# A change to a kernel

A Trainium2 kernel in raw Bass. Each change is traced through the code before it is run; then its result is given, and at the end why.

## The inputs

From the reference program:

~~~python
kernel_name = 'mk_adaln_d2_jaxref_r8_f3b044'
~~~

The reference program's inputs, by name, type and shape:

~~~text
L0_attn_x: float32 [32, 256, 128]
L0_attn_W_qkv: float32 [384, 128]
L0_attn_b_qkv: float32 [384]
L0_attn_W_out: float32 [128, 128]
L0_attn_b_out: float32 [128]
L0_ffn_Wr: float32 [128, 8]
L0_ffn_W1: float32 [8, 128, 512]
L0_ffn_W2: float32 [8, 512, 128]
L0_c: float32 [32, 128]
L0_wmod: float32 [128, 768]
L1_attn_ln_scale: float32 [128]
L1_attn_ln_bias: float32 [128]
L1_attn_wq: float32 [128, 128]
L1_attn_wk: float32 [128, 128]
L1_attn_wv: float32 [128, 128]
L1_ffn_rms_w: float32 [128]
L1_ffn_gate_w: float32 [8, 128]
L1_ffn_W1: float32 [8, 128, 512]
L1_ffn_b1: float32 [8, 512]
L1_ffn_W2: float32 [8, 512, 128]
L1_ffn_b2: float32 [8, 128]
L1_c: float32 [32, 128]
L1_wmod: float32 [128, 768]
~~~

## The kernel

This version passes the check below. Parts that the changes do not touch are left out, as marked.

~~~python
# ... lines 1 to 3 stand in the diff
F32 = mybir.dt.float32
BF16 = mybir.dt.bfloat16
I32 = mybir.dt.int32
ACT = mybir.ActivationFunctionType
ALU = mybir.AluOpType
AX = mybir.AxisListType
P = 128
B, S, D = 32, 256, 128
NT = S // P
# ... lines 13 to 17 left out
E, F = 8, 512
FC = F // P
VW, HW = 32, 16
VROW = 2 * (HH * VW + HW)
TOK = 256
TAIL = E
PADS = E + TAIL
TOKEN, REV, W0, W1 = range(D, D + 4)
W = D + 4
BASE, GATE, WX = W, W + D, W + 2 * D
WIDTH = {0: W, 1: WX}
REGION = B * S + TOK
SLOTS = {0: (2 * B * S + E * (TOK - 1)) // TOK, 1: (B * S + E * (TOK - 1)) // TOK}
SLOTS = {l: n + n % 2 for l, n in SLOTS.items()}
# ... lines 32 to 50 left out
        self.handle, self.per = handle, per
    def after(self, b, n=None):
        return 2 * self.per + b * self.per + (self.per if n is None else n)
class Transfers:
# ... lines 55 to 58 left out
    def start(self, eng):
        for h in self.handles:
            for x in h if isinstance(h, list) else [h]:
                eng.sem_inc(x, self.step * self.begun)
    def of(self, k):
        return self.step * (k + 1 + self.begun)
class Chain:
    def __init__(self, eng, handle):
        self.eng, self.handle, self.base, self.n = eng, handle, 0, 0
        self.meanwhile = None
    def link(self, ins):
        self.mark(ins)
        self.settle()
    def mark(self, ins):
        ins.then_inc(self.handle, 1)
        self.n += 1
    def settle(self):
        if self.meanwhile:
            work, self.meanwhile = self.meanwhile, None
            work()
        self.eng.wait_ge(self.handle, self.base + self.n)
    def settle_apart(self):
        self.settle()
        self.apart()
    def apart(self):
        self.eng.sem_inc(self.handle, 1)
        self.n += 1
    def loop(self, i, per):
        self.base, self.n, self.entry, self.per = self.n_before + i * per, 0, self.n_before, per
    def before(self):
        self.n_before = self.base + self.n
    def done(self, times):
        assert self.n == self.per, (self.n, self.per)
        self.base, self.n = self.entry + times * self.per, 0
def build(nc, a, out):
    with ExitStack() as ctx:
        def sb(name, shape, dt=F32):
            return ctx.enter_context(nc.sbuf_tensor(name, shape, dt))
        def sem(name):
            return ctx.enter_context(nc.semaphore(name))
# ... lines 99 to 103 left out
        gathered = [dram(f"gathered{l}", (E * REGION + TAIL * TOK, WIDTH[l])) for l in range(2)]
        expert_out = [dram("expert_out0", (CHOICES[0] * B * S + PADS * TOK, D)), out.rearrange("b s d -> (b s) d")]
# ... lines 106 to 115 left out
        region_row = sb("region_row", [P, E])
        tile_iota = sb("tile_iota", [P, SLOTS[0], E + 1])
# ... lines 118 to 134 left out
        w1 = sb("w1", [P, E, F])
        w2 = sb("w2", [P, E, FC, D])
        b1 = sb("b1", [P, E, FC])
        b2 = sb("b2", [P, E, D])
        X = [sb(f"X{u}", [P, NT, D]) for u in range(2)]
# ... lines 140 to 181 left out
        run = sb("run", [P, E])
        run_i = sb("run_i", [P, E], I32)
        cnt_i = sb("cnt_i", [P, E], I32)
        n_tiles = sb("n_tiles", [P, E])
        tile_base = sb("tile_base", [P, E + 1])
        reached = sb("reached", [P, SLOTS[0], E + 1])
        tile_tab = sb("tile_tab", [P, 4, SLOTS[0]])
        tile_e = sb("tile_e", [P, SLOTS[0]], I32)
        tile_row = sb("tile_row", [P, SLOTS[0]], I32)
        tile_rev = sb("tile_rev", [P, SLOTS[0]])
# ... lines 192 to 198 left out
        xtT = [sb(f"xtT{u}", [P, TOK]) for u in range(2)]
        hid = [sb(f"hid{u}", [P, FC, TOK]) for u in range(2)]
# ... lines 201 to 203 left out
        Bp = [ctx.enter_context(nc.psum_tensor(f"B{n}", [P, 2, NT, S], F32)) for n in range(2)]
# ... lines 205 to 209 left out
        loads = [
# ... lines 211 to 213 left out
            (rev_iota[:, :, :], a["rev_iota"]), (region_row[:, :], a["region_row"]),
            (tile_iota[:, :, :], a["tile_iota"]),
# ... lines 216 to 223 left out
        loaded, ready, modp, moded, mod_out = (sem(n) for n in
            ("setup_loaded", "setup_ready", "setup_products", "setup_modulation", "mod_rows_written"))
        stack_zero, stack_loaded = sem("setup_stack_zeroed"), sem("setup_stack_loaded")
        gates_out = sem("gate_rows_written")
        set_act, set_dve = sem("setup_act_order"), sem("setup_dve_order")
        with nc.Block() as block:
            @block.sync
            def _(sp):
                for dst, src in loads:
                    sp.dma_start(dst, src).then_inc(loaded, 16)
                sp.wait_ge(stack_zero, 2)
                for dst, src in stack_rows:
                    sp.dma_start(dst, src).then_inc(stack_loaded, 16)
# ... lines 237 to 266 left out
            def _(dve):
# ... lines 268 to 274 left out
                for u in range(2):
                    ch.mark(dve.memset(slots_of(vals[u])[:, :, :, :, HD], 1.0))
                ch.mark(dve.memset(ones_row[:, :], 1.0))
                ch.mark(dve.memset(eps_col[:, 0:1], EPS))
                ch.mark(dve.memset(eps_col[:, 1:2], EPS_IN))
                ch.mark(dve.memset(ones_col[:, :, :], 1.0))
                ch.mark(dve.memset(h3[:, :, :, :], 0.0))
                ch.mark(dve.memset(sel[:, :, :], 0.0))
                dve.wait_ge(loaded, 16 * len(loads))
                ch.mark(dve.tensor_copy(run[:, :], region_row[:, :]))
                ch.mark(dve.tensor_tensor(wq[:, :, :], wq[:, :, :], scale_row[:, :, :], ALU.mult))
                ch.mark(dve.tensor_tensor(qs_bias[:, :], qk_bias[:, 0:1], q_scale[:, 0:1], ALU.mult))
                dve.wait_ge(set_act, 1)
                ch.link(dve.tensor_scalar(silu[:, :, :], silu[:, :, :], 1.0, None, ALU.add))
                ch.link(dve.reciprocal(silu[:, :, :], silu[:, :, :]))
                dve.tensor_tensor(silu[:, :, :], silu[:, :, :], cT[:, :, :], ALU.mult).then_inc(ready, 1)
                for l in range(2):
# ... lines 292 to 296 left out
                    ch.mark(dve.tensor_copy(m[:, :, :].rearrange("p j b -> p (j b)"), M0[:, 0:6 * B]))
                    ch.mark(dve.tensor_copy(mod_sb[:, 0:512], am))
                    ch.link(dve.tensor_copy(mod_sb[:, 512:768], A[1][0:B, 0, :]))
                    n = 0
                    for j in (CA, CB):
                        dve.tensor_scalar(m[:, j, :], m[:, j, :], 1.0, None, ALU.add).then_inc(moded, 1)
                        dve.tensor_scalar(mod_sb[:, j * D:(j + 1) * D], mod_sb[:, j * D:(j + 1) * D], 1.0, None,
                                          ALU.add).then_inc(moded, 1)
                    for j in (GA, GB):
                        for g, t in ((m[:, j, :], qk[:, 0, 0:B]), (mod_sb[:, j * D:(j + 1) * D], qk[0:B, 1, 0:D])):
                            ch.link(dve.tensor_scalar(t, g, 0.0, 2.0, ALU.is_ge, ALU.mult))
                            ch.link(dve.tensor_scalar(t, t, -1.0, None, ALU.add))
                            ch.link(dve.scalar_tensor_tensor(out=g, in0=g, scalar=-1.0, in1=g, op0=ALU.mult, op1=ALU.max))
                            dve.scalar_tensor_tensor(out=g, in0=g, scalar=0.25, in1=t, op0=ALU.max, op1=ALU.mult)\
                                .then_inc(moded, 1)
                dve.wait_ge(modp, 3)
                ch.link(dve.tensor_tensor(out_bias[:, :], M1[:, 0:1], vo_bias[:, 1:2], ALU.add))
                dve.wait_ge(moded, 16)
                ch.link(dve.tensor_scalar(gob[:, :], modT[0][:, GA, :], out_bias[:, 0:1], None, ALU.mult))
# ... lines 316 to 330 left out
def attention(nc, l, g):
    (X, XR, X1, st, mv, rs, xn, hT, rem, parts, stack, vals, mx, mneg, mrow, probs, heads, rsum, On, OnT, yT,
     st2, mv2, rs2, shift, shift2, xn2, front_rows, back_rows, xb, qs_bias, h2, h3, h2T, eps_col, lg, rt, r1, sel, slot_in, token_ids, run) = (g[n] for n in (
        "X XR X1 st mv rs xn hT rem parts stack vals mx mneg mrow probs heads rsum On OnT yT "
        "st2 mv2 rs2 shift shift2 xn2 front_rows back_rows xb qs_bias h2 h3 h2T eps_col lg rt r1 sel slot_in token_ids run").split())
    A, Bp, M0, M1, M0b, ident, ident_b, slope_ident, dist = (g[n] for n in
        "A Bp M0 M1 M0b ident ident_b slope_ident dist".split())
    wq, wk, wv, wo, qk_bias, q_scale, modT, gob, gate_w, ln_cols = (g[n] for n in
        "wq wk wv wo qk_bias q_scale modT gob gate_w ln_cols".split())
    before_tri, ones_b, rev_iota, mod_rows, gathered, x_view, region_row = (g[n] for n in
        "before_tri ones_b rev_iota mod_rows gathered x_view region_row".split())
# ... lines 342 to 347 stand in the diff
        return nc.alloc_semaphore(f"L{l}_{name}")
    def signal(name, per):
        return Signal(sem(name), per)
# ... lines 351 to 356 stand in the diff
    front_in = transfers("front_in", 4)
    back_in = transfers("back_in", 1 if l else 2)
    x2_out = transfers("x2_out", 1)
    x2_in = transfers("x2_in", 1)
    ga_in = transfers("ga_in", 1)
    stack_in = Transfers([[sem(f"stack_in{u}{h}") for h in range(2)] for u in range(2)], len(PRODUCTS))
    m_in = Transfers([[sem(f"m_in{u}{h}") for h in range(2)] for u in range(2)], 1)
# ... lines 364 to 382 left out
    qk_high, qk_rem, qk_mid, split = signals("qk_high", "qk_rem", "qk_mid", "split")
    if l == 1:
        h3_ready = signal("h3_ready", 1)
        x2_ready, h_rows, base_ready, h_stats, h_rsqrt, rms_stats, rms_rsqrt, wv_ready = signals(
            "x2_ready", "h_rows", "base_ready", "h_stats", "h_rsqrt", "rms_stats", "rms_rsqrt", "wv_ready")
    dve_order, act_order, pool_order = sem("dve_order"), sem("act_order"), sem("pool_order")
    def start(eng, *sigs):
        for s in sigs:
            eng.sem_inc(s.handle, 2 * s.per)
    with nc.Block() as block:
        @block.sync
        def _(sp):
            def rows_of(view, b):
                return view[bass.ds(b, 1)].rearrange("o p t d -> (o p) t d")
            def mod_of(layer, b, first, n):
                return mod_rows[layer][bass.ds(b, 1), first * D:(first + n) * D]\
                    .rearrange("o (j d) -> o j d", j=n).broadcast_to([P, n, D])
            def load_front(b, k, u):
                if l == 0:
                    sp.wait_ge(xn_ready.handle, xn_ready.after(b - 2))
                    sp.dma_start(X[u][:, :, :], rows_of(x_view[0], b)).then_inc(x_in[u], 16)
                else:
                    sp.wait_ge(h_rows.handle, h_rows.after(b - 2))
                    sp.wait_ge(x2_out[u], x2_out.of(k - 1))
                    sp.dma_start(X[u][:, :, :], rows_of(x_view[1], b)).then_inc(x_in[u], 16)
                    for c in range(2):
                        sp.dma_start(Y[u][:, c, :, :], rows_of(y_view[c], b)).then_inc(front_in[u], 16)
                    sp.dma_start(front_rows[u][:, 0:2, :], mod_of(1, b, SA, 2)).then_inc(front_in[u], 16)
                    sp.dma_start(gb_row[u][:, :, :], mod_of(0, b, GB, 1)).then_inc(front_in[u], 16)
            def load_back(b, k, u):
                sp.wait_ge(h2_ready.handle, h2_ready.after(b - 2))
                if l == 0:
                    sp.dma_start(XR[u][:, :, :], rows_of(x_view[0], b)).then_inc(back_in[u], 16)
                sp.dma_start(back_rows[u][:, 1:3, :], mod_of(l, b, SB, 2)).then_inc(back_in[u], 16)
            def store_x2(b, k, u):
                sp.wait_ge(x2_ready.handle, x2_ready.after(b))
                sp.dma_start(rows_of(x_view[2], b), X[u][:, :, :]).then_inc(x2_out[u], 16)
# ... lines 420 to 423 left out
            def load_ga(b, k, u):
                sp.wait_ge(wv_ready.handle, wv_ready.after(b - 2))
                sp.dma_start(ga_rows[u][:, :], gate_rows[bass.ds(b, 1), :].broadcast_to([P, 2 * D])).then_inc(ga_in[u], 16)
            def stack_up(b, k, u, half):
                if half == 0:
                    sp.wait_ge(split.handle, split.after(b))
                sp.wait_ge(b_scores.handle, b_scores.after(b - 2, 4 * half + 4))
                for r, (pq, pk) in enumerate(PRODUCTS):
                    src = parts[u][:, :, :, :].rearrange("p q r s -> p (q r) s")
                    sp.dma_start(stack[u][HD * r:HD * r + HD, HH * half:HH * half + HH, :, :],
                                 src[64 * half:64 * half + 64, pq:4 + pk:3 + pk - pq, :])\
                        .then_inc(stack_in[u][half], 16)
            def stack_max(b, k, u, half):
                sp.wait_ge(mT_read.handle, mT_read.after(b, half + 1))
                sp.dma_start(stack[u][MROW:MROW + 2, HH * half:HH * half + HH, 0, :], mrow[half][:, :])\
                    .then_inc(m_in[u][half], 16)
            def load_gate(b, k, u, q, v):
                scattered_before(sp, q, v)
                sp.dma_start(h3[:, v, :, GATE:WX], mod_rows[1][bass.ds(b, 1), GB * D:(GB + 1) * D]
                             .rearrange("o (j d) -> o j d", j=1).broadcast_to([P, NT, D])).then_inc(gate_in[v], 16)
# ... lines 444 to 457 stand in the diff
                    stack_max(*at(-1), 1)
                if l and at(2):
                    store_x2(*at(2))
                    load_ga(*at(2))
                if at(-1):
                    load_back(*at(-1))
                if at(3) and l == 0:
                    load_front(*at(3))
                if at(1):
                    stack_up(*at(1), 0)
                if at(-2):
                    if l:
                        load_gate(*held(at, -2))
                    else:
# ... lines 472 to 484 stand in the diff
        @block.gpsimd
        def _(pool):
            start(pool, split, h2_ready, *([wv_ready, x2_ready] if l else []))
            ch = Chain(pool, pool_order)
            def low_part(b, k, u):
                pool.wait_ge(qk_mid.handle, qk_mid.after(b))
                pool.tensor_tensor(parts[u][:, :, 2, :], rem[:, :, :], parts[u][:, :, 1, :], ALU.subtract)\
                    .then_inc(split.handle, 1)
            def add_experts(b, k, u):
# ... lines 494 to 496 left out
                ch.link(pool.tensor_tensor(y[:, 0, :, :], y[:, 0, :, :], y[:, 1, :, :], ALU.add))
                ch.link(pool.tensor_tensor(y[:, 0, :, :], y[:, 0, :, :], gb_row[u][:, :, :].broadcast_to([P, NT, D]), ALU.mult))
                pool.tensor_tensor(X[u][:, :, :], X[u][:, :, :], y[:, 0, :, :], ALU.add).then_inc(x2_ready.handle, 1)
            def gate_values(b, k, u):
                pool.wait_ge(ga_in[u], ga_in.of(k))
                pool.wait_ge(v_proj.handle, v_proj.after(b - 2))
                pool.tensor_tensor(wv_ga[u][:, :], wv_id[:, :], ga_rows[u][:, :], ALU.mult).then_inc(wv_ready.handle, 1)
            def modulate(b, k, u, q, v):
# ... lines 505 to 507 left out
                ch.link(pool.tensor_tensor(h2[:, v, :, 0:D], xn2[:, :, :],
                                           back_rows[u][:, CB - GA:CB - GA + 1, :].broadcast_to([P, NT, D]), ALU.mult))
                pool.tensor_tensor(h2[:, v, :, 0:D], h2[:, v, :, 0:D],
                                   back_rows[u][:, SB - GA:SB - GA + 1, :].broadcast_to([P, NT, D]), ALU.add)\
                    .then_inc(h2_ready.handle, 1)
            def scatter(b, k, u, q, v):
# ... lines 514 to 517 left out
                for c in range(n_choice):
                    for t in range(NT):
                        place = slot_in[v // GROUP][:, c, u * NT + t:u * NT + t + 1]
                        pool.indirect_dma_start(gathered[l], bass.IndirectOffsetOnAxis(ap=place, axis=0),
# ... lines 522 to 537 left out
        def _(act):
            start(act, xn2_ready, h_rows if l else xn_ready, rsqrt, h_ready, v_ready, onT_read, y_read, rsqrt2, h2T_read, w_exp, mT_read, b_exp, o_read, qk_high, qk_mid)
# ... lines 540 to 543 left out
            def rsqrt_of(b, var, dst, ready, sig, eps=eps_col[:, 0:1]):
                act.wait_ge(ready.handle, ready.after(b))
                ch.link(act.activation(dst, var, ACT.Ln, bias=eps))
                act.activation(dst, dst, ACT.Exp, scale=-0.5).then_inc(sig.handle, 1)
            def first_rsqrt(b, k, u):
                rsqrt_of(b, mv[u][:, :, 1], rs[u][:, :], stats, rsqrt)
            def inner_rsqrt(b, k, u):
                rsqrt_of(b, mv[u][:, :, 1], rs[u][:, :], h_stats, h_rsqrt, eps_col[:, 1:2])
# ... lines 552 to 555 left out
            def normed(x, scale, dst, sig, bias=None):
                for t in range(NT):
                    if bias is None:
                        ins = act.activation(dst[:, t, :], x[:, t, :], ACT.Copy, scale=scale[:, t:t + 1])
                    else:
                        ins = act.activation(dst[:, t, :], x[:, t, :], ACT.Identity, bias=bias[:, t:t + 1],
                                             scale=scale[:, t:t + 1])
                    if t < NT - 1:
                        ch.mark(ins)
                ins.then_inc(sig.handle, 1)
            def first_norm(b, k, u):
                act.wait_ge(shifted.handle, shifted.after(b))
                act.wait_ge(xn_T.handle, xn_T.after(b - 2))
                normed(X[u], rs[u], xn[u], h_rows if l else xn_ready, shift[u])
# ... lines 570 to 576 left out
            def first_h(b, k, u):
                act.wait_ge(xn_T.handle, xn_T.after(b))
                act.wait_ge(v_proj.handle, v_proj.after(b - 2))
                act.activation(hT[u][:, :], M0[:, 0:S], ACT.Identity,
                               bias=ln_cols[:, 1:2] if l else mod[:, SA, bass.ds(b, 1)],
                               scale=ln_cols[:, 0:1] if l else mod[:, CA, bass.ds(b, 1)]).then_inc(h_ready.handle, 1)
            def high_part(b, k, u):
# ... lines 584 to 586 left out
                src, dst = Bp[0][:, 0, :, :], parts[u][:, :, 0, :]
                if l:
                    ins = act.activation(dst, src, ACT.Copy)
                else:
                    ch.mark(act.activation(dst[:, 0, :], src[:, 0, :], ACT.Identity, bias=qs_bias[:, 0:1]))
                    ins = act.activation(dst[:, 1, :], src[:, 1, :], ACT.Identity, bias=qk_bias[:, 1:2])
# ... lines 593 to 620 left out
            def read_y(b, k, u):
                act.wait_ge(y_proj.handle, y_proj.after(b))
                act.activation(yT[:, :], M0[:, S:2 * S], ACT.Identity, bias=gob[:, bass.ds(b, 1)],
                               scale=mod[:, GA, bass.ds(b, 1)]).then_inc(y_read.handle, 1)
# ... lines 625 to 630 left out
            def weights(b, k, u):
# ... lines 632 to 636 left out
            def tick(at):
# ... lines 638 to 668 left out
                if group_done(at, -4):
                    weights(*at(-4))
# ... lines 671 to 683 left out
        def _(dve):
            start(dve, stats, shifted, shifted2, x1_ready, stats2, logits_read, slots_ready, pos_read,
                  sel_ready, w_den, a_max, o_norm, m_split, qk_rem)
            if l == 1:
                start(dve, xn_ready, h_stats, rms_stats, base_ready)
            ch = Chain(dve, dve_order)
            if l == 1:
                ch.link(dve.tensor_copy(run[:, :], region_row[:, :]))
            def aggregate(st, mv, sig=None):
                ch.settle_apart()
                for t in range(NT):
                    ins = dve.bn_aggr(mv[:, t, :], st[:, t, :])
                    if t < NT - 1 or sig is None:
                        ch.mark(ins)
                ch.settle()
                if sig is not None:
                    ins.then_inc(sig.handle, 1)
            def moments(x, st, mv, sig):
                for t in range(NT):
                    ch.mark(dve.bn_stats(st[:, t, :], x[:, t, :]))
                aggregate(st, mv, sig)
            def normed(x, mv, rs, dst, sig):
                for t in range(NT):
                    ins = dve.tensor_scalar(dst[:, t, :], x[:, t, :], mv[:, t, 0:1], rs[:, t:t + 1],
                                            ALU.subtract, ALU.mult)
                    if t < NT - 1:
                        ch.mark(ins)
                ins.then_inc(sig.handle, 1)
                ch.settle()
            def first_stats(b, k, u):
                dve.wait_ge(x_in[u], x_in.of(k))
                moments(X[u], st, mv[u], stats)
            def shift_of(mv, rs, dst, sig):
                dve.scalar_tensor_tensor(out=dst[:, :], in0=mv[:, :, 0], scalar=-1.0, in1=rs[:, :], op0=ALU.mult,
                                         op1=ALU.mult).then_inc(sig.handle, 1)
# ... lines 719 to 724 left out
            def added_stats(b, k, u):
                dve.wait_ge(x2_ready.handle, x2_ready.after(b))
                moments(X[u], st, mv[u], stats)
            def modulate_rows(b, k, u):
                dve.wait_ge(h_rows.handle, h_rows.after(b))
                ch.link(dve.tensor_tensor(xn[u][:, :, :], xn[u][:, :, :],
                                          front_rows[u][:, CA:CA + 1, :].broadcast_to([P, NT, D]), ALU.mult))
                ch.link(dve.tensor_tensor(xn[u][:, :, :], xn[u][:, :, :],
                                          front_rows[u][:, SA:SA + 1, :].broadcast_to([P, NT, D]), ALU.add))
            def inner_stats(b, k, u):
                moments(xn[u], st, mv[u], h_stats)
# ... lines 736 to 738 left out
            def remainder(b, k, u):
                dve.wait_ge(qk_high.handle, qk_high.after(b))
                dve.wait_ge(split.handle, split.after(b - 1))
                src, high = Bp[0][:, 0, :, :], parts[u][:, :, 0, :]
                if l:
                    ins = dve.tensor_tensor(rem[:, :, :], src, high, ALU.subtract)
                else:
                    ch.mark(dve.scalar_tensor_tensor(out=rem[:, 0, :], in0=src[:, 0, :], scalar=qs_bias[:, 0:1],
                                                     in1=high[:, 0, :], op0=ALU.add, op1=ALU.subtract))
                    ins = dve.scalar_tensor_tensor(out=rem[:, 1, :], in0=src[:, 1, :], scalar=qk_bias[:, 1:2],
                                                   in1=high[:, 1, :], op0=ALU.add, op1=ALU.subtract)
                ins.then_inc(qk_rem.handle, 1)
            def row_max(b, k, u, h):
# ... lines 752 to 754 left out
                dve.tensor_reduce(mx[u][:, h, :], A[h % 2][:, :, :], AX.X, ALU.max).then_inc(a_max.handle, 1)
            def split_max(b, k, u, half):
# ... lines 757 to 759 left out
                ch.link(dve.tensor_scalar(mneg[:, half, :, 0, :], v, -1.0, None, ALU.mult))
                dve.scalar_tensor_tensor(out=mneg[:, half, :, 1, :], in0=v, scalar=-1.0, in1=mneg[:, half, :, 0, :],
                                         op0=ALU.mult, op1=ALU.subtract).then_inc(m_split.handle, 1)
            def normalise(b, k, u, s):
# ... lines 764 to 772 left out
                dve.tensor_tensor(On[u][:, :, HH * s:HH * s + HH, :], o[:, :, :, 0:HD],
                                  rsum[:, :, :].unsqueeze(3).broadcast_to([P, NT, HH, HD]), ALU.mult)\
# ... lines 775 to 777 left out
            def gated_base(b, k, u):
# ... lines 779 to 781 left out
                dve.tensor_tensor(xb[u][:, :, :], XR[u][:, :, :],
                                  M0[:, :].rearrange("p (t n) -> p t n", t=NT)[:, :, D:2 * D], ALU.add)\
                    .then_inc(base_ready.handle, 1)
            def residual(b, k, u, q, v):
                if l:
# ... lines 787 to 789 left out
                    dve.tensor_tensor(x1_of(u, v), On[u][:, :, :, :].rearrange("p t h d -> p t (h d)"), xb[u][:, :, :],
                                      ALU.add).then_inc(x1_ready.handle, 1)
                else:
# ... lines 793 to 795 left out
                    dve.tensor_tensor(X1[u][:, :, :], XR[u][:, :, :], M0[:, 0:S].rearrange("p (t d) -> p t d", t=NT),
                                      ALU.add).then_inc(x1_ready.handle, 1)
# ... lines 798 to 800 left out
            def rms_moments(b, k, u, q, v):
                dve.wait_ge(h2_ready.handle, h2_ready.after(b))
                for t in range(NT):
                    ch.mark(dve.bn_stats(st2[:, t, :], h2[:, v, t, 0:D]))
                aggregate(st2, mv2)
                ch.link(dve.tensor_tensor(mv2[:, :, 0], mv2[:, :, 0], mv2[:, :, 0], ALU.mult))
                dve.tensor_tensor(mv2[:, :, 1], mv2[:, :, 1], mv2[:, :, 0], ALU.add).then_inc(rms_stats.handle, 1)
            def first_of(src, top, eq, cand, idx, dst):
                ch.link(dve.tensor_reduce(top, src, AX.X, ALU.max))
                ch.link(dve.tensor_tensor(eq, src, top.unsqueeze(2).broadcast_to([P, GT, E]), ALU.is_equal))
                ch.link(dve.tensor_tensor(cand, eq, rev_iota[:, :, :], ALU.mult))
                ch.link(dve.tensor_reduce(idx, cand, AX.X, ALU.max))
                ch.link(dve.tensor_tensor(dst, rev_iota[:, :, :], idx.unsqueeze(2).broadcast_to([P, GT, E]),
# ... lines 814 to 820 left out
            def choose_first(b, k, u, q, v):
                row = group_rows(v)
                ch.mark(dve.tensor_scalar(row[:, :, TOKEN], token_ids[:, bass.ds(b - (GROUP - 1), GROUP), :]
                                          .rearrange("p o t -> p (o t)"), 1.0, None, ALU.mult))
                dve.wait_ge(logits_read.handle, logits_read.after(b))
                first_of(lg[:, :, :], r1[:, 0, :], rt[:, 0, :, :], rt[:, 1, :, :], row[:, :, REV], rt[:, 2, :, :])
                if l:
                    dve.wait_ge(pos.handle, pos.after(k - 1))
                    dve.tensor_copy(sel[:, 0:GT, :], rt[:, 2, :, :]).then_inc(sel_ready.handle, 1)
                    dve.tensor_tensor(rt[:, 3, :, :], lg[:, :, :], r1[:, 0, :].unsqueeze(2).broadcast_to([P, GT, E]),
                                      ALU.subtract).then_inc(w_den.handle, 1)
            def choose_second(b, k, u, q, v):
                ch.link(dve.scalar_tensor_tensor(out=rt[:, 3, :, :], in0=rt[:, 2, :, :], scalar=-BIG, in1=lg[:, :, :],
                                                 op0=ALU.mult, op1=ALU.add))
                first_of(rt[:, 3, :, :], r1[:, 2, :], rt[:, 0, :, :], rt[:, 1, :, :], r1[:, 3, :], rt[:, 4, :, :])
                dve.wait_ge(pos.handle, pos.after(k - 1))
                dve.tensor_tensor(sel[:, 0:GT, :], rt[:, 2, :, :], rt[:, 4, :, :], ALU.add).then_inc(sel_ready.handle, 1)
                dve.tensor_tensor(r1[:, 4, :], r1[:, 2, :], r1[:, 0, :], ALU.subtract).then_inc(w_den.handle, 1)
            def weigh_choices(b, k, u, q, v):
                row = group_rows(v)
                dve.wait_ge(w_exp.handle, w_exp.after(k))
                if l:
                    ch.link(dve.tensor_reduce(r1[:, 6, :], rt[:, 4, :, :], AX.X, ALU.add))
                    ch.mark(dve.reciprocal(row[:, :, W0], r1[:, 6, :]))
                else:
                    ch.link(dve.tensor_scalar(r1[:, 6, :], r1[:, 5, :], 1.0, None, ALU.add))
                    ch.link(dve.reciprocal(row[:, :, W0], r1[:, 6, :]))
                    ch.mark(dve.tensor_tensor(row[:, :, W1], r1[:, 5, :], row[:, :, W0], ALU.mult))
            def place(b, k, u, q, v):
                dve.wait_ge(pos.handle, pos.after(k))
                ch.settle()
                ch.link(dve.tensor_tensor(rt[:, 5, :, :], M0[:, PS:PS + GT * E].rearrange("p (t e) -> p t e", t=GT),
                                          run[:, :].unsqueeze(1).broadcast_to([P, GT, E]), ALU.add))
                dve.tensor_tensor(run[:, :], run[:, :], M0[:, PS + GT * E:PS + GT * E + E], ALU.add)\
                    .then_inc(pos_read.handle, 1)
                for c in range(n_choice):
                    ch.link(dve.tensor_tensor(rt[:, 6 + c, :, :], rt[:, 2 + 2 * c, :, :], rt[:, 5, :, :], ALU.mult))
                for c in range(n_choice):
                    ch.mark(dve.tensor_reduce(r1[:, 8 + c, :], rt[:, 6 + c, :, :], AX.X, ALU.add))
                ch.settle()
                dve.wait_ge(pos_read.handle, pos_read.after(k))
                dve.tensor_copy(slot_in[v // GROUP][:, 0:n_choice, :], r1[:, 8:8 + n_choice, :]).then_inc(slots_ready.handle, 1)
            def tick(at):
# ... lines 864 to 916 left out
                step(normalise, -1, 0)
                group(l, weigh_choices, -4)
                layer(0, second_shift, -2)
                maxima(13, 1)
                rows(1, rms_moments, -2)
                group(l, place, -4)
                maxima(14, 1)
# ... lines 924 to 929 stand in the diff
            def turn(tiles, ready, b, sig):
                pe.wait_ge(ready.handle, ready.after(b))
                for t in range(NT):
                    ins = pe.transpose(M0[:, t * P:(t + 1) * P], tiles[t], ident[:, :])
                ins.then_inc(sig.handle, 1)
            def by_tile(x):
                return [x[:, t, 0:D] for t in range(NT)]
# ... lines 937 to 1104 left out
def experts(nc, l, g):
    extra = [g["probs"][u][:, :, 0, :] for u in range(2)]
    (ident, a, region_row, tile_iota, run, run_i, cnt_i, n_tiles, tile_base, reached, tile_tab,
     tile_e, tile_row, tile_rev, first_choice, row_weight, row_dest, w1, w2, b1, b2, w1s, w2s, row_end, xt, xtT, hid, yt, A, Bp,
     M0, M1, ln_cols, gathered, expert_out) = (g[n] for n in (
        "ident a region_row tile_iota run run_i cnt_i n_tiles tile_base reached tile_tab "
        "tile_e tile_row tile_rev first_choice row_weight row_dest w1 w2 b1 b2 w1s w2s row_end xt xtT hid yt A Bp "
        "M0 M1 ln_cols gathered expert_out").split())
    slots = SLOTS[l]
    pairs = slots // 2
    def sem(name):
# ... lines 1116 to 1123 stand in the diff
    xt_T, xtT_ready, w1_staged, w2_staged, end_read, routed, first, hidden, second, y_done = signals(
        "xt_T", "xtT_ready", "w1_staged", "w2_staged", "end_read", "routed", "first_products", "hidden", "second_products", "y_done")
    dve_order, pool_order = sem("tiles_dve_order"), sem("tiles_pool_order")
    def tile(k, n):
        return k * 2 + n, k + n // 2, n % 2
    def scattered_before(eng, s):
        if s >= HELD:
            eng.wait_ge(yt_out[s % HELD], yt_out.of(s // HELD - 1))
    with nc.Block() as block:
        @block.sync
# ... lines 1134 to 1149 stand in the diff
                sp.wait_ge(end_read.handle, end_read.after(s - 2))
                sp.dma_start(xt[u][:, :, :], gathered[l][bass.ds(row, TOK), 0:W].rearrange("(t p) d -> p t d", p=P))\
                    .then_inc(xt_in[u], 16)
            def load_extra(s, k, u):
                row = sp.value_load(tile_row[0:1, bass.ds(s, 1)], min_val=0, max_val=E * REGION + (TAIL - 1) * TOK)
                sp.wait_ge(y_done.handle, y_done.after(s - 2))
                sp.dma_start(extra[u], gathered[l][bass.ds(row, TOK), BASE:WX].rearrange("(t p) d -> p t d", p=P))\
                    .then_inc(extra_in[u], 16)
# ... lines 1158 to 1168 left out
        def _(pool):
            ch = Chain(pool, pool_order)
            def scatter(s, k, u):
                pool.wait_ge(y_done.handle, y_done.after(s))
                ch.apart()
                for t in range(NT):
                    dest = bass.IndirectOffsetOnAxis(ap=row_dest[s % HELD][:, t:t + 1], axis=0)
# ... lines 1176 to 1180 left out
                    ins.then_inc(yt_out[s % HELD], 16)
            for k in range(pairs):
                for n in range(2):
                    scatter(*tile(k, n))
            for s in range(slots - HELD, slots):
                pool.wait_ge(yt_out[s % HELD], yt_out.of(s // HELD))
        @block.vector
        def _(dve):
# ... lines 1189 to 1218 stand in the diff
                dve.tensor_scalar(w1s[u][:, :], w1[:, bass.ds(e, 1), :].rearrange("p o f -> p (o f)"), 1.0, None, ALU.mult)\
                    .then_inc(w1_staged.handle, 1)
                return e
            def stage_w2(s, k, u, e):
                dve.wait_ge(second.handle, second.after(s - 2))
                dve.tensor_scalar(w2s[u][:, :, :], w2[:, bass.ds(e, 1), :, :].rearrange("p o f d -> p (o f) d"),
                                  1.0, None, ALU.mult).then_inc(w2_staged.handle, 1)
            def read_end(s, k, u):
                dve.wait_ge(xt_in[u], xt_in.of(k))
                dve.wait_ge(routed.handle, routed.after(s - 2))
                ch.settle()
                dve.tensor_copy(row_end[u][:, :, :], xt[u][:, :, D:W]).then_inc(end_read.handle, 1)
            def read_xT(s, k, u):
                dve.wait_ge(xt_T.handle, xt_T.after(s))
                dve.tensor_copy(xtT[u][:, :], (M0, M1)[u][:, 0:TOK]).then_inc(xtT_ready.handle, 1)
            def route(s, k, u):
# ... lines 1235 to 1237 left out
                if l == 0:
                    is_first = first_choice[u]
                    ch.link(dve.tensor_scalar(is_first[:, 0, :], x[:, :, REV - D], tile_rev[:, bass.ds(s, 1)], None, ALU.is_equal))
                    ch.mark(dve.tensor_tensor(w[:, 0, :], is_first[:, 0, :], x[:, :, W0 - D], ALU.mult))
                    ch.link(dve.tensor_scalar(is_first[:, 1, :], is_first[:, 0, :], -1.0, 1.0, ALU.mult, ALU.add))
                    ch.link(dve.tensor_tensor(w[:, 1, :], is_first[:, 1, :], x[:, :, W1 - D], ALU.mult))
                    ch.mark(dve.tensor_tensor(w[:, 0, :], w[:, 0, :], w[:, 1, :], ALU.add))
                    scattered_before(dve, s)
                    dve.scalar_tensor_tensor(out=row_dest[s % HELD][:, :], in0=is_first[:, 1, :], scalar=float(B * S),
                                             in1=x[:, :, TOKEN - D], op0=ALU.mult, op1=ALU.add).then_inc(routed.handle, 1)
                else:
                    ch.mark(dve.tensor_scalar(w[:, 0, :], x[:, :, W0 - D], 1.0, None, ALU.mult))
                    scattered_before(dve, s)
                    dve.tensor_scalar(row_dest[s % HELD][:, :], x[:, :, TOKEN - D], 1.0, None, ALU.mult).then_inc(routed.handle, 1)
            def read_y(s, k, u):
# ... lines 1253 to 1257 left out
                ch.settle()
                y = yt[s % HELD]
                if l:
                    e = dve.value_load(tile_e[0:1, bass.ds(s, 1)], min_val=0, max_val=E - 1)
                    ch.link(dve.tensor_tensor(y[:, :, :], A[u][:, :, 0:D], b2[:, bass.ds(e, 1), :].broadcast_to([P, NT, D]),
                                              ALU.add))
                    for t in range(NT):
                        ch.mark(dve.scalar_tensor_tensor(out=y[:, t, :], in0=y[:, t, :], scalar=row_weight[u][:, 0, t:t + 1],
                                                         in1=extra[u][:, t, D:2 * D], op0=ALU.mult, op1=ALU.mult))
                    ch.settle()
                    ins = dve.tensor_tensor(y[:, :, :], y[:, :, :], extra[u][:, :, 0:D], ALU.add)
                else:
                    for t in range(NT):
                        ins = dve.tensor_scalar(y[:, t, :], A[u][:, t, 0:D], row_weight[u][:, 0, t:t + 1], None, ALU.mult)
# ... lines 1272 to 1290 left out
                e = stage_w1(*tile(0, n))
                ends(0, n)
                stage_w2(*tile(0, n), e)
            for k in range(pairs):
                pair(k, k < pairs - 1)
        @block.scalar
        def _(act):
            act.sem_inc(hidden.handle, 2)
# ... lines 1299 to 1305 stand in the diff
                src = Bp[u][:, :, :, :].rearrange("p j t s -> p (j t) s")
                if l == 0:
                    act.activation(hid[u][:, :, :], src, ACT.Relu).then_inc(hidden.handle, 1)
                else:
                    e = act.value_load(tile_e[0:1, bass.ds(s, 1)], min_val=0, max_val=E - 1)
                    for f in range(FC):
                        ins = act.activation(hid[u][:, f, :], src[:, f, :], ACT.Silu,
                                             bias=b1[:, bass.ds(e, 1), f:f + 1].rearrange("p o f -> p (o f)"))
                    ins.then_inc(hidden.handle, 1)
            def read_xT(s, k, u):
                act.wait_ge(xt_T.handle, xt_T.after(s))
                act.activation(xtT[u][:, :], (M0, M1)[u][:, 0:TOK], ACT.Identity, scale=ln_cols[:, 2:3])\
# ... lines 1318 to 1321 left out
            for k in range(pairs):
                for n in range(2):
                    activate(*tile(k, n))
                if l and k < pairs - 1:
                    for n in range(2):
                        read_xT(*tile(k, n + 2))
        @block.tensor
# ... lines 1329 to 1335 stand in the diff
                for t in range(NT):
                    ins = pe.transpose((M0, M1)[u][:, t * P:(t + 1) * P], xt[u][:, t, 0:D], ident[:, :])
                ins.then_inc(xt_T.handle, 1)
            def to_hidden(s, k, u):
                pe.wait_ge(w1_staged.handle, w1_staged.after(s))
                pe.wait_ge(xtT_ready.handle, xtT_ready.after(s))
                pe.wait_ge(hidden.handle, hidden.after(s - 2))
                dst = Bp[u][:, :, :, :].rearrange("p j t s -> p (j t) s")
                for f in range(FC):
                    ins = pe.matmul(dst[:, f, :], w1s[u][:, f * P:(f + 1) * P], xtT[u][:, :], start=True, stop=True)
# ... lines 1346 to 1369 left out
def inputs_of(x):
    import numpy as np
# ... lines 1372 to 1386 left out
    in_block = (pos[None, :] // BLOCK == np.arange(NB)[:, None]).astype(float)
    side = np.sign(pos[None, :] // BLOCK - np.arange(NB)[:, None]).astype(float)
# ... lines 1389 to 1396 left out
    slots = SLOTS[0]
    pads = np.zeros((PADS * TOK, WX), f)
    pads[:, TOKEN] = B * S + np.arange(PADS * TOK)
    pads[:, REV] = -1.0
    return {
# ... lines 1402 to 1406 left out
        "rev_iota": np.broadcast_to(E - np.arange(E, dtype=f), (P, GT, E)).copy(),
        "region_row": np.broadcast_to(np.arange(E, dtype=f) * REGION, (P, E)).copy(),
        "tile_iota": np.broadcast_to(np.arange(slots, dtype=f)[None, :, None], (P, slots, E + 1)).copy(),
        "token_ids": (np.arange(P)[:, None, None] + S * np.arange(B)[None, :, None]
                      + P * np.arange(NT)[None, None, :]).astype(f),
        "pads": pads, "block_rows": bits(rows.reshape(2 * NB, H, 2, S)), "max_rows": bits(max_rows),
# ... lines 1413 to 1418 left out
        "q_scale": q_scale, "scale_row": np.broadcast_to(q_scale.T[None], (P, 2, P)).copy(),
# ... lines 1420 to 1431 left out
def kernel(**inputs):
    import numpy as np
    import concourse.bacc as bacc
    from concourse.bass_utils import run_bass_kernel_spmd as launch
# ... lines 1436 to 1442 left out
~~~

## The check

Each version is built for the chip and then run in the instruction-level simulator with its race detector on. The run must end, and the outputs must be finite and agree with the reference within bounds. A version can fail by a data race, a semaphore race, a deadlock, NaN or inf, wrong values, a read of memory that it has not written, or a refusal by the build. The simulator fills memory that was never written with NaN and refuses most reads of bytes that still belong to an earlier tile.

## Change 1, to the kernel above

~~~diff
--- before.py
+++ after.py
@@ -1,3 +1,4 @@
+import itertools
 from contextlib import ExitStack
 import concourse.bass as bass
 from concourse import mybir
@@ -342,6 +343,9 @@
     gate_rows, ga_rows, wv_ga, wv_id = (g[n] for n in "gate_rows ga_rows wv_ga wv_id".split())
     gb_row, ones_col, Y, expert_out, XR, a, w1, w2, b1, b2 = (g[n] for n in
         "gb_row ones_col Y expert_out XR a w1 w2 b1 b2".split())
+    tile_iota, run_i, cnt_i, n_tiles, tile_base, reached, tile_tab, tile_e, tile_row, tile_rev = (g[n] for n in
+        "tile_iota run_i cnt_i n_tiles tile_base reached tile_tab tile_e tile_row tile_rev".split())
+    slots = SLOTS[l]
     n_choice = CHOICES[l]
     mod = modT[l]
     def sem(name):
@@ -351,6 +355,7 @@
     def signals(*names, per=1):
         return [signal(n, per) for n in names]
     weights_in, lin_in = sem("weights_in"), sem("lin_in")
+    run_ready, padded = sem("run_ready"), sem("slack_padded")
     def transfers(name, dmas, begun=1, n=2):
         return Transfers([sem(f"{name}{u}") for u in range(n)], dmas, begun)
     x_in = transfers("x_in", 1)
@@ -444,14 +449,18 @@
             def store_x1(b, k, u):
                 sp.wait_ge(x1_ready.handle, x1_ready.after(b))
                 sp.dma_start(rows_of(x_view[1 + 2 * l], b), X1[u][:, :, :]).then_inc(x1_out[u], 16)
-            weights = [(w1[:, :, :], a[f"w1_{l}"]), (w2[:, :, :, :], a[f"w2_{l}"])]
+            weights = [piece for e in range(E) for piece in
+                       ((w1[:, e, :], a[f"w1_{l}"][:, e, :]), (w2[:, e, :, :], a[f"w2_{l}"][:, e, :, :]))]
             if l == 1:
                 weights += [(b1[:, :, :], a["b1"]), (b2[:, :, :], a["b2"].broadcast_to([P, E, D]))]
                 for u in range(2):
                     sp.dma_start(stack[u][BROW:BROW + 2 * NB, :, 0, :], a["no_rows"].bitcast(BF16)).then_inc(lin_in, 16)
+            more_weights = iter(weights)
             for t in (x_in, stack_in, m_in, x1_out, front_in, back_in, x2_out, x2_in, ga_in, gate_in):
                 t.start(sp)
             def tick(at):
+                if l and at(3):
+                    load_front(*at(3))
                 if at(0):
                     stack_up(*at(0), 1)
                 if at(-1):
@@ -472,13 +481,20 @@
                         store_x1(*at(-2))
                 if l and at(1):
                     load_x2(*at(1))
-                if l and at(3):
-                    load_front(*at(3))
                 if at(0):
                     stack_max(*at(0), 0)
-            for dst, src in weights:
-                sp.dma_start(dst, src).then_inc(weights_in, 16)
+                if at(-2):
+                    for dst, src in itertools.islice(more_weights, 1):
+                        sp.dma_start(dst, src).then_inc(weights_in, 16)
             run_ticks(tick)
+            pads = a["pads"][:, 0:WIDTH[l]].rearrange("(j r) w -> j r w", r=TOK)
+            sp.dma_start(gathered[l][E * REGION:E * REGION + TAIL * TOK, :].rearrange("(j r) w -> j r w", r=TOK),
+                         pads[E:PADS]).then_inc(padded, 16)
+            sp.wait_ge(run_ready, 1)
+            for e in range(E):
+                r = sp.value_load(run_i[0:1, e:e + 1], min_val=e * REGION, max_val=(e + 1) * REGION - TOK)
+                sp.dma_start(gathered[l][bass.ds(r, TOK), :], pads[e]).then_inc(padded, 16)
+            sp.wait_ge(padded, 16 * (E + 1))
             sp.wait_ge(weights_in, 16 * len(weights))
             for u in range(2):
                 sp.wait_ge(*((x2_in[u], x2_in.of(B // 2 - 1)) if l else (x1_out[u], x1_out.of(B // 2 - 1))))
@@ -924,6 +940,30 @@
                 layer(1, inner_norm, 2)
                 maxima(15, 1)
             run_ticks(tick)
+            dve.tensor_copy(run_i[:, :], run[:, :]).then_inc(run_ready, 1)
+            ch.link(dve.tensor_tensor(n_tiles[:, :], run[:, :], region_row[:, :], ALU.subtract))
+            ch.link(dve.tensor_scalar(n_tiles[:, :], n_tiles[:, :], float(TOK - 1), None, ALU.add))
+            ch.link(dve.tensor_copy(cnt_i[:, :], n_tiles[:, :]))
+            ch.link(dve.tensor_scalar(cnt_i[:, :], cnt_i[:, :], TOK.bit_length() - 1, None, ALU.logical_shift_right))
+            ch.mark(dve.tensor_copy(n_tiles[:, :], cnt_i[:, :]))
+            ch.link(dve.memset(tile_base[:, 0:1], 0.0))
+            for e in range(E):
+                ch.link(dve.tensor_tensor(tile_base[:, e + 1:e + 2], tile_base[:, e:e + 1], n_tiles[:, e:e + 1], ALU.add))
+            base = tile_base[:, :].unsqueeze(1).broadcast_to([P, slots, E + 1])
+            r = reached[:, 0:slots, :]
+            tab = tile_tab[:, :, 0:slots]
+            ch.link(dve.tensor_tensor(r, tile_iota[:, 0:slots, :], base, ALU.is_ge))
+            ch.link(dve.tensor_reduce(tab[:, 0, :], r, AX.X, ALU.add))
+            ch.link(dve.tensor_tensor(r, r, base, ALU.mult))
+            ch.link(dve.tensor_reduce(tab[:, 1, :], r, AX.X, ALU.max))
+            ch.link(dve.tensor_tensor(tab[:, 1, :], tile_iota[:, 0:slots, 0], tab[:, 1, :], ALU.subtract))
+            ch.link(dve.tensor_scalar(tab[:, 0, :], tab[:, 0, :], -1.0, None, ALU.add))
+            ch.link(dve.tensor_scalar(tab[:, 1, :], tab[:, 1, :], float(TOK), None, ALU.mult))
+            ch.mark(dve.scalar_tensor_tensor(out=tile_row[:, 0:slots], in0=tab[:, 0, :], scalar=float(REGION),
+                                             in1=tab[:, 1, :], op0=ALU.mult, op1=ALU.add))
+            ch.mark(dve.tensor_scalar(tile_rev[:, 0:slots], tab[:, 0, :], -1.0, float(E), ALU.mult, ALU.add))
+            ch.link(dve.tensor_scalar(tile_e[:, 0:slots], tab[:, 0, :], float(E - 1), None, ALU.min))
+            ch.settle()
         @block.tensor
         def _(pe):
             start(pe, xn_T, qk_proj, v_proj, on_T, y_proj, y_T, h2_T, logits, pos, a_scores, m_T, b_scores, pv, o_T)
@@ -1116,8 +1156,6 @@
         return nc.alloc_semaphore(f"L{l}_{name}")
     def signals(*names):
         return [Signal(sem(n), 1) for n in names]
-    run_ready, table_ready = sem("run_ready"), sem("table_ready")
-    zeroed = sem("slack_zeroed")
     xt_in = Transfers([sem(f"xt_in{u}") for u in range(2)], 1)
     yt_out = Transfers([sem(f"yt_out{v}") for v in range(HELD)], NT, 0)
     extra_in = Transfers([sem(f"extra_in{u}") for u in range(2)], 1)
@@ -1134,16 +1172,6 @@
         def _(sp):
             xt_in.start(sp)
             extra_in.start(sp)
-            pads = a["pads"][:, 0:WIDTH[l]].rearrange("(j r) w -> j r w", r=TOK)
-            sp.dma_start(gathered[l][E * REGION:E * REGION + TAIL * TOK, :].rearrange("(j r) w -> j r w", r=TOK),
-                         pads[E:PADS]).then_inc(zeroed, 16)
-            sp.wait_ge(run_ready, 1)
-            for e in range(E):
-                r = sp.value_load(run_i[0:1, e:e + 1], min_val=e * REGION, max_val=(e + 1) * REGION - TOK)
-                sp.dma_start(gathered[l][bass.ds(r, TOK), :], pads[e])\
-                    .then_inc(zeroed, 16)
-            sp.wait_ge(table_ready, 1)
-            sp.wait_ge(zeroed, 16 * (E + 1))
             def load_tile(s, k, u):
                 row = sp.value_load(tile_row[0:1, bass.ds(s, 1)], min_val=0, max_val=E * REGION + (TAIL - 1) * TOK)
                 sp.wait_ge(xt_T.handle, xt_T.after(s - 2))
@@ -1189,30 +1217,6 @@
             ch = Chain(dve, dve_order)
             for s in (w1_staged, w2_staged, end_read, routed, y_done) + (() if l else (xtT_ready,)):
                 dve.sem_inc(s.handle, 2)
-            dve.tensor_copy(run_i[:, :], run[:, :]).then_inc(run_ready, 1)
-            ch.link(dve.tensor_tensor(n_tiles[:, :], run[:, :], region_row[:, :], ALU.subtract))
-            ch.link(dve.tensor_scalar(n_tiles[:, :], n_tiles[:, :], float(TOK - 1), None, ALU.add))
-            ch.link(dve.tensor_copy(cnt_i[:, :], n_tiles[:, :]))
-            ch.link(dve.tensor_scalar(cnt_i[:, :], cnt_i[:, :], TOK.bit_length() - 1, None, ALU.logical_shift_right))
-            ch.mark(dve.tensor_copy(n_tiles[:, :], cnt_i[:, :]))
-            ch.link(dve.memset(tile_base[:, 0:1], 0.0))
-            for e in range(E):
-                ch.link(dve.tensor_tensor(tile_base[:, e + 1:e + 2], tile_base[:, e:e + 1], n_tiles[:, e:e + 1], ALU.add))
-            base = tile_base[:, :].unsqueeze(1).broadcast_to([P, slots, E + 1])
-            r = reached[:, 0:slots, :]
-            tab = tile_tab[:, :, 0:slots]
-            ch.link(dve.tensor_tensor(r, tile_iota[:, 0:slots, :], base, ALU.is_ge))
-            ch.link(dve.tensor_reduce(tab[:, 0, :], r, AX.X, ALU.add))
-            ch.link(dve.tensor_tensor(r, r, base, ALU.mult))
-            ch.link(dve.tensor_reduce(tab[:, 1, :], r, AX.X, ALU.max))
-            ch.link(dve.tensor_tensor(tab[:, 1, :], tile_iota[:, 0:slots, 0], tab[:, 1, :], ALU.subtract))
-            ch.link(dve.tensor_scalar(tab[:, 0, :], tab[:, 0, :], -1.0, None, ALU.add))
-            ch.link(dve.tensor_scalar(tab[:, 1, :], tab[:, 1, :], float(TOK), None, ALU.mult))
-            ch.mark(dve.scalar_tensor_tensor(out=tile_row[:, 0:slots], in0=tab[:, 0, :], scalar=float(REGION),
-                                             in1=tab[:, 1, :], op0=ALU.mult, op1=ALU.add))
-            ch.mark(dve.tensor_scalar(tile_rev[:, 0:slots], tab[:, 0, :], -1.0, float(E), ALU.mult, ALU.add))
-            ch.link(dve.tensor_scalar(tile_e[:, 0:slots], tab[:, 0, :], float(E - 1), None, ALU.min))
-            dve.sem_inc(table_ready, 1)
             def stage_w1(s, k, u):
                 e = dve.value_load(tile_e[0:1, bass.ds(s, 1)], min_val=0, max_val=E - 1)
                 dve.wait_ge(first.handle, first.after(s - 2))
@@ -1299,7 +1303,6 @@
             if l:
                 act.sem_inc(xtT_ready.handle, 2)
             act.preload_act_table(ACT.Silu if l else ACT.Relu)
-            act.wait_ge(table_ready, 1)
             def activate(s, k, u):
                 act.wait_ge(first.handle, first.after(s))
                 act.wait_ge(second.handle, second.after(s - 2))
@@ -1329,7 +1332,6 @@
         def _(pe):
             for s in (xt_T, first, second):
                 pe.sem_inc(s.handle, 2)
-            pe.wait_ge(table_ready, 1)
             def turn_x(s, k, u):
                 pe.wait_ge(xt_in[u], xt_in.of(k))
                 pe.wait_ge(xtT_ready.handle, xtT_ready.after(s - 2))
~~~

### Trace

1. Hunks in order.
 - Import of `itertools`.
 - `attention` unpacks the tile-table buffers and sets `slots`.
 - New semaphores `run_ready` and `padded` in `attention`.
 - Sync queue: `weights` is cut into per-expert pieces (16 for l=0, 18 for l=1) and drawn through `more_weights`, one per tick under `if at(-2)`.
 - Sync queue, l=1: `load_front(*at(3))` moves from near the tick's end to its start. It writes `X[u]`, `Y[u]`, `front_rows[u]`, `gb_row[u]`.
 - Sync tail: pad DMAs into `gathered[l]`, reading `run_i`, plus a wait on `padded`.
 - Vector tail: `run_i` and the table (`tile_row`, `tile_rev`, `tile_e`).
 - `experts` loses the same code, its `zeroed`, `run_ready` and `table_ready`, and two `wait_ge(table_ready, 1)`.

2. New names. `run_i`, `cnt_i`, `n_tiles`, `tile_base`, `reached`, `tile_tab`, `tile_e`, `tile_row` and `tile_rev` are `sb(...)` tensors already fetched from `g` by `experts`; `tile_iota` is in `loads`. `slots` is `SLOTS[l]`: for l=0, (16384 + 8*255)/256 = 71, made even to 72; for l=1, (8192 + 2040)/256 = 39, made 40. Both fit the allocated `SLOTS[0]`. No tensor is added, so space is unchanged.

3. Weight pieces. `w1[:, e, :]` and `a[f"w1_{l}"][:, e, :]` are both [128, 512]; the `w2` pieces are both [128, 4, 128]. If each of 32 batches is traced separately, `at(-2)` holds 32 times, and 16 or 18 pieces are all drawn. The first trip takes w1 of expert 0, the 16th w2 of expert 7, and for l=1 the 17th and 18th are `b1` and `b2`. The total of 256 or 288 matches `sp.wait_ge(weights_in, 16 * len(weights))`. Would a hardware loop replay pieces? `Chain.loop` hints at one, but `run_ticks` is in lines left out, so this cannot be decided. It stays a risk.

4. Table on the vector queue. `run` is last changed in `place`, with `.then_inc(pos_read.handle, 1)`, and `place` then waits `pos_read.after(k)` before `slot_in`. So `tensor_copy(run_i, run)` reads a finished value. Each dependent pair after it is separated by `ch.link`, which waits on the chain. The marked copy to `n_tiles` is followed by a linked memset, whose wait counts both. `tile_row` and `tile_rev` are marked and `tile_e` is linked, so all three have finished by that wait. The removed `table_ready` waits covered scalar and tensor starts; the table now ends inside the earlier block.

5. Pads. `run_ready` goes to 1 once per layer's own semaphore. Eight dynamic DMAs plus one static DMA give 16*9 = 144, equal to `16 * (E + 1)`. They may now run beside the last `indirect_dma_start` into `gathered[l]`, which nothing on the sync queue awaits. The scatter rows lie below `run[e]`, and the pad rows are `run[e]` to `run[e]+255`, so the actual rows are disjoint. How the detector bounds an indirect destination is not stated; no finding rests on it.

6. `load_front` at the head of tick i, l=1: it loads batch i+3. Its waits are `h_rows.after(b - 2)`, batch i+1, and `x2_out.of(k - 1)`, the store of batch i+1. `store_x2(*at(2))` of tick i-1 issued that store, so the wait can be met. With i=0: batch 3, waiting for batch 1, stored in tick -1. With i=28: batch 31, waiting for batch 29, stored in tick 27. No cycle shows here.

7. Do those waits protect every buffer overwritten? `X[u]`: `added_stats` and `first_norm` read it before `h_rows`, and the store is awaited. `Y[u]` and `gb_row[u]`: pool `add_experts` uses them before `x2_ready`, which precedes `h_rows`. These three close.

8. `front_rows[u]` is different. Its reader is `modulate_rows`: `dve.wait_ge(h_rows.handle, h_rows.after(b))`, then a multiply by `front_rows[u][:, CA:CA + 1, :]`, then an add of `front_rows[u][:, SA:SA + 1, :]`. The reader starts after the same increment that frees the loader. For i=4: `h_rows` of batch 5 lets the vector engine begin reading `front_rows[1]`, and also lets the sync queue issue batch 7's DMA into `front_rows[1][:, 0:2, :]`. Neither wait names the end of those reads.

9. Was the old place protected? In the old tick i, `stack_up(*at(1), 0)` came first and executed `sp.wait_ge(split.handle, split.after(b))` for batch i+1. That `split` follows `qk_mid`, from the projection of batch i+1's modulated rows, so `modulate_rows(i+1)` had finished. With i=4 the old load of batch 7 followed `split` of batch 5. The new load precedes it; the latest such wait is from tick 3, for batch 4.

10. Could another earlier wait still close it? `store_x2` of batch i+1 waits `x2_ready`, earlier than modulation. `load_ga` waits `wv_ready` of batch i-1; `load_back` in tick i-1 waits `h2_ready` of batch i-4. These do not name modulation of batch i+1. `stack_max(*at(0), 0)` ends tick i-1 with `mT_read` of batch i-1; it would order the read if the vector tick ran `modulate_rows` before the maxima behind that half. That part of the vector tick and `load_x2` are left out. The only printed clue is `layer(1, inner_norm, 2)` standing between `maxima(14, 1)` and `maxima(15, 1)`, late in the tick, and inner normalisation follows modulation. That suggests a late read without proving it.

11. Does hardware order close it? The sync DMA and the vector read are on separate processors; the Trainium skill's architecture page says that engines run in parallel and synchronize only through semaphores. The DMA's delay of about two microseconds is not an ordering.

12. Weighing: the strongest finding is the write-after-read on `front_rows[u]` in layer 1, whose old separating wait, `split` of batch i+1, now comes after the load. The pad and scatter overlap is secondary, and the traced piece count is open. The forecast is a data race, with doubt left for the unseen vector order that might close it.

Verdict before the run: it fails with a data race (chance of passing: 35 in 100).

### Result

The version failed with a data race.

~~~text
RaceCondition: Single-core race (core 0)
WRITE(front_rows0) without proper synchronization with prior op READ(front_rows0) which is DVE instruction #2562, but this WRITE is only synchronized with DVE instructions through #2561. The current op is SDMA packets on HWDGE queue of SP (qSPDynamicHW) engines 0,1,2,3,4,5,6,7,8,9,10,11,12,13,14,15 (#723 on engine 0).
Prior Instruction I-26139 : DVE TensorTensor wait:S[L1_h_rows]>=3 out=[dt.float32@xn0_set:[[256, 128], [1, 256]]] in=[dt.float32@xn0_set:[[256, 128], [1, 256]], dt.float32@front_rows0_set+128:[[384, 128], [0, 2], [1, 128]]] op=AluOpType.mult  update:S[L1_dve_order]++1
Current Instruction I-21426 :  SP DMACopy out=[dt.float32@front_rows0_set:[[384, 128], [1, 256]]] in=[dt.float32@mod_rows1_set+1536:[[0, 128], [1, 256]]] queue=qSPDynamicHW mode=Copy oob_is_err=True cce_op=AluOpType.bypass single_packet=False ant_dge_precooked=True  update:S[L1_front_in0]+=16
~~~

## Trying a fix

Step 8 found this fault. `L1_h_rows` >= 3 is `after(0)`: DVE #2562 is batch 0's `CA` multiply in `modulate_rows`, and SP's write to `front_rows0` is batch 2's load. The repair must make that load wait for `inner_stats`, which follows both linked reads.

~~~diff
--- before.py
+++ after.py
@@ -409,4 +409,5 @@
                 else:
                     sp.wait_ge(h_rows.handle, h_rows.after(b - 2))
+                    sp.wait_ge(h_stats.handle, h_stats.after(b - 2))
                     sp.wait_ge(x2_out[u], x2_out.of(k - 1))
                     sp.dma_start(X[u][:, :, :], rows_of(x_view[1], b)).then_inc(x_in[u], 16)
~~~

`h_stats` rises once per batch, after both linked reads of `front_rows[u]`, and starts at 2, so batches 0 and 1 pass. The load stays at the head of the tick. The new risk is a deadlock: sync now waits for batch i+1's inner statistics before issuing `stack_up` for batch i, half 1. The vector order is partly left out, but `inner_norm` at offset 2 suggests those statistics come by tick i-1. Later faults in layer 1 could still show. Chance of passing: 82 in 100.

The patched version passed the check.

The run confirms that with `h_stats.after(b - 2)` the race is gone and no deadlock follows; the patched version was not run on a chip. The patch cures the fault and keeps `load_front` first, but the loads of `X`, `Y` and `gb_row` now wait for `h_stats` too. "The repair must" is too strong: a signal raised at the end of `modulate_rows` would also serve. The forecast's vector order was a guess at left-out lines.

## Why change 1 failed

The code gives this rule: a signal that frees a buffer must come after its last reader. The increment of `first_norm` lets the multiply by `front_rows[u][:, CA:CA + 1, :]` begin; it does not say that the multiply ended.

Before the change, `stack_up(*at(1), 0)` came earlier in the tick, and its `split.after(b)` follows the projection, hence the modulation.

A chip could be harmed (not run): the Trainium skill's architecture page says that engines run in parallel and that unsynchronised access to the same memory is a real hazard, so new rows could replace those still being read.

The trace in hindsight. The forecast before the first run was right. Steps 8 and 9 decided it.

One false phrase is in step 10: "`stack_max(*at(0), 0)` ends tick i-1". In the changed code the `itertools.islice` block follows it, with no wait, so the finding stands. Step 1 also miscounts: the diff removes three `wait_ge(table_ready, 1)`, since `sp.wait_ge(table_ready, 1)` goes too, and step 4 names only the scalar and tensor ones; the finding does not rest on this. The other counts hold (72 and 40 slots, 16 and 18 pieces, 144).

Step 10's doubt rested on left-out vector lines and a guess from `inner_norm`. Trip i = -1, not traced, closes the `stack_max` part: in tick -2, `at(0)` is batch -2, so there is no `stack_max`.

The patched version keeps the piecewise weights and the pad DMAs beside the scatter, so the check accepts both; that says nothing about the chip.

To carry over. When a prefetch is moved ahead of another wait on its queue, check for each destination buffer that a wait still before it follows the last read; a signal that merely starts a reader does not free what it reads. Test the first reuse trip, where other waits may not exist yet.
